# A change to a kernel

A Trainium2 kernel in Tile. Each change is traced through the code before it is run; then its result is given, and at the end why.

## The inputs

From the reference program:

~~~python
kernel_name = 'mk_decoder_postln_d4_seqx_r8_d4c26f'
~~~

The reference program's inputs, by name, type and shape:

~~~text
x: float32 [64, 64, 256]
ctx_2048: float32 [64, 64, 256]
mask_1xSxS2_ff0: float32 [1, 64, 64]
L0_attn_q_w: float32 [256, 256]
L0_attn_q_b: float32 [256]
L0_attn_k_w: float32 [16, 256]
L0_attn_k_b: float32 [16]
L0_attn_v_w: float32 [16, 256]
L0_attn_v_b: float32 [16]
L0_attn_o_w: float32 [256, 256]
L0_attn_o_b: float32 [256]
L0_ffn_wq_gate: int32 [704, 256]
L0_ffn_s_gate: float32 [704]
L0_ffn_wq_up: int32 [704, 256]
L0_ffn_s_up: float32 [704]
L0_ffn_wq_down: int32 [256, 704]
L0_ffn_s_down: float32 [256]
L1_attn_Wq: float32 [256, 2048]
L1_attn_bq: float32 [2048]
L1_attn_Wk: float32 [256, 128]
L1_attn_bk: float32 [128]
L1_attn_Wv: float32 [256, 128]
L1_attn_bv: float32 [128]
L1_attn_Wo: float32 [2048, 256]
L1_attn_bo: float32 [256]
L1_xattn_gamma: float32 []
L1_ffn_W_g: float32 [1024, 256]
L1_ffn_W_u: float32 [1024, 256]
L1_ffn_W_d: float32 [256, 1024]
L2_attn_w_qkv: float32 [768, 256]
L2_attn_w_swiglu: float32 [2048, 256]
L2_attn_w_out: float32 [256, 1024]
L2_xattn_w: float32 [256]
L2_xattn_u: float32 [256]
L2_ffn_weight: bfloat16 [256, 256]
L2_ffn_bias: bfloat16 [256]
L3_attn_Wq: float32 [256, 2048]
L3_attn_Wk: float32 [256, 2048]
L3_attn_Wv: float32 [256, 2048]
L3_attn_Wproj: float32 [2048, 256]
L3_attn_q_rms_w: float32 [128]
L3_attn_k_rms_w: float32 [128]
L3_attn_subln_w: float32 [128]
L3_xattn_Wq: float32 [256, 2048]
L3_xattn_bq: float32 [2048]
L3_xattn_Wk: float32 [256, 512]
L3_xattn_bk: float32 [512]
L3_xattn_Wv: float32 [256, 512]
L3_xattn_bv: float32 [512]
L3_xattn_Wo: float32 [2048, 256]
L3_xattn_qn_w: float32 [128]
L3_xattn_kn_w: float32 [128]
L3_ffn_w_fc: float32 [1024, 256]
L3_ffn_w_proj: float32 [256, 1024]
~~~

## The kernel

This version passes the check below. Parts that the changes do not touch are left out, as marked.

~~~python
import math
from contextlib import ExitStack
from types import SimpleNamespace
import concourse.bass as bass
import concourse.tile as tile
from concourse import bass_isa, mybir
from concourse.masks import make_identity
from concourse._compat import with_exitstack
F32 = mybir.dt.float32
BF16 = mybir.dt.bfloat16
FP8 = mybir.dt.float8e4
I32 = mybir.dt.int32
# ... lines 13 to 16 left out
P = 128
D = 256
S = 64
TG = 4
NTOK = TG * P
# ... lines 22 to 26 left out
class Linear:
    def __init__(self, dec, shared):
        self.dec, self.nc, nc = dec, dec.nc, dec.nc
# ... lines 30 to 32 left out
        self.bias = new([D], BF16, "l2_fb")
# ... lines 34 to 38 left out
        nc.vector.tensor_scalar(self.wq, w, rws, None, ALU.mult, saturate=False)
        self.cols = dec.small(dec.n_groups, "xmax", bufs=1)
    def all_max(self, col, tag):
        nc, dec = self.nc, self.dec
# ... lines 43 to 51 left out
    def scales(self):
        nc, dec = self.nc, self.dec
        col = dec.small(1, "xmax1", bufs=1)
        nc.vector.tensor_reduce(col, self.cols, AX.X, ALU.max)
        xs, self.rxs = self.all_max(col, "x")
        self.sc = dec.small(1, "xsws", bufs=1)
        nc.vector.tensor_tensor(self.sc, xs, self.ws, ALU.mult)
    def parts(self, g, pool, bank):
        nc, dec = self.nc, self.dec
        x, st = dec.X[g], {}
        def turn():
            st["ps"] = [dec.transpose4([x[:, t, c * P : (c + 1) * P] for t in range(TG)], "xt") for c in range(2)]
        def quantized():
            st["xq"] = pool.tile([P, 2, NTOK], FP8, tag="xq8", name="xq8", bufs=1)
            for c in range(2):
                nc.vector.tensor_scalar(st["xq"][:, c, :], st["ps"][c], self.rxs, None, ALU.mult, saturate=False)
        def tiles(t0):
            ps = bank("o8").rearrange("p (t d) -> p t d", t=2)
            for i in range(2):
                at = (t0 + i) * P
                for c in range(2):
                    nc.tensor.matmul(
                        ps[:, i, :], st["xq"][:, c, at : at + P], self.wq[:, c, :], start=c == 0, stop=c == 1
                    )
            y = pool.tile([P, 2, D], BF16, tag="y8", name="y8", bufs=1)
            nc.scalar.activation(y, ps, AF.Copy, scale=self.sc)
            nc.vector.tensor_tensor(y, y, self.bias.unsqueeze(1).broadcast_to([P, 2, D]), ALU.add)
            nc.vector.tensor_tensor(x[:, t0 : t0 + 2, :], y, x[:, t0 : t0 + 2, :], ALU.add)
        ends = dec.normalized_parts(x, x)
        return [turn, quantized, lambda: tiles(0), lambda: tiles(2), *ends]
    def first(self, pool, bank, fill):
# ... lines 83 to 89 stand in the diff
        mv = dec.smallp.tile([P, TG, 2], F32, tag="bnmv", name="bnmv", bufs=4)
        rstd, nb = dec.small(TG, "rstd", bufs=4), dec.small(TG, "nmr", bufs=4)
        def product(t):
            cols = slice(t * P, (t + 1) * P)
            for c in range(2):
# ... lines 95 to 101 left out
            nc.scalar.activation(y[:, t, :], self.banks[:, t % 2, :], AF.Copy, scale=self.sc)
        def rows(t):
            st = dec.smallp.tile([P, 6], F32, tag="bnst1", name="bnst1", bufs=4)
            r, b = rstd[:, t : t + 1], nb[:, t : t + 1]
            nc.vector.tensor_tensor(y[:, t, :], y[:, t, :], self.bias, ALU.add)
            nc.vector.tensor_tensor(x[:, t, :], y[:, t, :], x[:, t, :], ALU.add)
            nc.vector.bn_stats(st, x[:, t, :])
            nc.vector.bn_aggr(mv[:, t, :], st)
            dec.rsqrt(r, mv[:, t, 1:2], 1.0, 1e-5)
            nc.vector.scalar_tensor_tensor(b, mv[:, t, 0:1], -1.0, r, ALU.mult, ALU.mult)
# ... lines 112 to 124 stand in the diff
                self.dram[g, t, i] = dec.tc.dram_tile([P, 512], F32, name=f"l3x_kv{i}_{g}_{t}")
        self.units = list(self.dram)
        self.tiles = set(tiles)
    def load(self):
        self.w = self.dec.keys_values_weight("l3x_wkv0")
    def fill(self, n, pool, tag, bufs, banks, copy):
        dec = self.dec
        while n and self.units:
            n -= 1
            g, t, i = self.units.pop(0)
            ps = dec.bank("kv", bufs=banks)
            for c in range(2):
                dec.nc.tensor.matmul(
                    ps, dec.CT[g][:, c, t * P : (t + 1) * P], self.w[:, i, c, :], start=c == 0, stop=c == 1
                )
            out = pool.tile([P, 512], F32, tag=tag, name="kv", bufs=bufs)
            copy(out, ps)
            dec.nc.scalar.dma_start(out=self.dram[g, t, i], in_=out)
class L1Ffn:
    EPS = 1e-8
    def __init__(self, dec, shared):
        self.dec, self.nc, self.shared, self.state = dec, dec.nc, shared, {}
        self.ident = shared.tile([P, P], BF16, tag="ident", name="ident")
        self.nc.vector.tensor_copy(self.ident, dec.ident)
    def load(self):
        dec, names = self.dec, ("l1_wg", "l1_wu", "l1_wd")
# ... lines 151 to 154 left out
        for w, out, name in zip(self.raw, self.out, names):
            n = dec.ins[name].shape[1]
            dec.load(w.rearrange("p (c n) -> p c n", n=n), dec.ins[name].rearrange("(c p) n -> p c n", p=P))
            self.signs.append(out.rearrange("p (c n) -> p c n", n=n))
# ... lines 159 to 170 left out
    def quantize(self, g, pool=None):
        nc, dec, pool = self.nc, self.dec, pool or self.shared
# ... lines 173 to 176 left out
        st = {}
# ... lines 178 to 198 left out
    def turn(self, g, banks, row_banks, pool=None):
        nc, dec, pool = self.nc, self.dec, pool or self.shared
        xq, am = self.state[g]
        flat = lambda ps: ps if len(ps.shape) == 2 else ps.rearrange("p i n -> p (i n)")
        ps = flat(banks).bitcast(BF16).rearrange("p (c n) -> p c n", c=2)
        for c in range(2):
            for t in range(TG):
                nc.tensor.transpose(ps[:, c, t * P : (t + 1) * P], xq[:, t, c * P : (c + 1) * P], self.ident)
        xt = pool.tile([P, 2, NTOK], BF16, tag="xt", name="xt")
        nc.scalar.copy(xt, ps)
        ps = flat(row_banks)
        for t in range(TG):
            nc.tensor.matmul(
                ps[:, t * P : (t + 1) * P], am[:, t : t + 1].broadcast_to([P, P]), dec.ident, start=True, stop=True
            )
        rows = pool.tile([P, NTOK], F32, tag="rows", name="rows")
        nc.scalar.copy(rows, ps)
        self.state[g] = xt, rows, am
class Decoder:
# ... lines 218 to 220 left out
        self.n_groups = ins["x"].shape[0] // NTOK
        self.turn = 0
    def pool(self, ctx, name, bufs=2, **kw):
        return ctx.enter_context(self.tc.tile_pool(name=name, bufs=bufs, **kw))
    def copy(self, out, in_):
        self.turn ^= 1
        if self.turn:
            self.nc.scalar.copy(out, in_)
        else:
            self.nc.vector.tensor_copy(out, in_)
    def bank(self, name, tag="mm", bufs=4):
        return self.psum.tile([P, 512], F32, tag=tag, name=name, bufs=bufs)
    def small(self, n, tag, bufs=6):
        return self.smallp.tile([P, n], F32, tag=tag, name=tag, bufs=bufs)
    def rsqrt(self, out, in_, scale, eps):
        nc = self.nc
        nc.vector.tensor_scalar(out, in_, scale, eps, ALU.mult, ALU.add)
        n = out.shape[-1]
        nc.gpsimd.tensor_tensor(out, out, self.neg_half[:, :n], ALU.pow)
    def transpose4(self, in_blocks, name):
        ps = self.bank(name, tag="tr", bufs=2)
        for j, blk in enumerate(in_blocks):
            self.nc.tensor.transpose(ps[:, j * P : (j + 1) * P], blk, self.ident)
        return ps
    def transposed(self, src, pool, tag, bufs=None):
        xt = pool.tile([P, 2, NTOK], F32, tag=tag, name=tag, bufs=bufs)
        for c in range(2):
            ps = self.transpose4([src[:, t, c * P : (c + 1) * P] for t in range(TG)], tag)
            self.copy(xt[:, c, :], ps)
        return xt
    def mean_rstd(self, src, n_tiles, eps):
# ... lines 252 to 254 left out
        st = self.smallp.tile([P, n_tiles, 6 * parts], F32, tag="bnst", name="bnst", bufs=4)
        mv = self.smallp.tile([P, n_tiles, 2], F32, tag="bnmv", name="bnmv", bufs=4)
        for t in range(n_tiles):
            for i in range(parts):
                nc.vector.bn_stats(
                    st[:, t, 6 * i : 6 * i + 6], src[:, t, i * 512 : min(n, (i + 1) * 512)]
                )
            nc.vector.bn_aggr(mv[:, t, :], st[:, t, :])
        rstd = self.small(n_tiles, "rstd", bufs=4)
        self.rsqrt(rstd, mv[:, :, 1], 1.0, eps)
        return mv, rstd
    def layernorm(self, out, z, eps=1e-5):
        mv, rstd = self.mean_rstd(z, TG, eps)
        for t in range(TG):
# ... lines 269 to 274 stand in the diff
    def normalized_parts(self, out, z):
        nc, st = self.nc, {}
        def statistics():
            mv, rstd = self.mean_rstd(z, TG, 1e-5)
            st["mv"], st["rstd"] = mv, rstd
        def apply():
            nb = self.small(TG, "nmr", bufs=4)
            rstd = st["rstd"]
            nc.vector.scalar_tensor_tensor(nb, st["mv"][:, :, 0], -1.0, rstd, ALU.mult, ALU.mult)
            for t in range(TG):
                nc.scalar.activation(
                    out[:, t, :], z[:, t, :], AF.Identity, bias=nb[:, t : t + 1], scale=rstd[:, t : t + 1]
                )
        return [statistics, apply]
    def softmax_rows(self, p, scores, n, scale, sums):
        nc = self.nc
        nb = self.small(n, "nb", bufs=8)
        nc.vector.tensor_reduce(nb, scores, AX.X, ALU.max, negate=True)
        if scale != 1.0:
            nc.vector.tensor_scalar_mul(nb, nb, scale)
        for i in range(n):
            nc.scalar.activation(
# ... lines 297 to 299 left out
                bias=nb[:, i : i + 1],
                scale=scale,
                accum_out=sums[:, i : i + 1],
            )
    def pipeline(self, items, stages):
        state = {}
        for step in range(len(items) + len(stages) - 1):
            for s in reversed(range(len(stages))):
                i = step - s
                if 0 <= i < len(items):
                    state[i] = stages[s](*items[i], state.get(i))
                    if s == len(stages) - 1:
                        del state[i]
# ... lines 313 to 328 left out
    def add_row(self, ps, row, start=False, stop=True):
        self.nc.tensor.matmul(ps, self.ones_row, row, start=start, stop=stop)
    def run(self, layers):
        tc, nc, ctx = self.tc, self.nc, self.ctx
        self.const = self.pool(ctx, "const", 1)
        self.smallp = self.pool(ctx, "small", 4)
        self.xpool = self.pool(ctx, "xpool", 1)
        self.ring = self.pool(ctx, "ring", 8)
        self.X, self.CT, self.cns, self.l3_rows = [], [], [], []
        for g in range(self.n_groups):
            self.X.append(self.xpool.tile([P, TG, D], F32, tag=f"x{g}", name=f"x{g}"))
            self.CT.append(self.xpool.tile([P, 2, NTOK], F32, tag=f"ct{g}", name=f"ct{g}"))
# ... lines 341 to 345 left out
        steps = [
# ... lines 347 to 360 left out
    def load_context(self, g):
        rows = slice(g * NTOK, (g + 1) * NTOK)
# ... lines 363 to 367 left out
    def constants(self):
# ... lines 369 to 403 left out
        for r in range(4):
            rows = self.in8[r * 32 : (r + 1) * 32, :]
            keep(rows, [[-8, 4]], 0, 1, 0.0)
            keep(rows, [[8, 4]], 7, -1, 0.0)
    def tile_sum(self, state, g, t, z, a, b):
        nc = self.nc
        if t == 0:
            state[g, "mv"] = self.smallp.tile([P, TG, 2], F32, tag="bnmv", name="bnmv", bufs=4)
        st = self.smallp.tile([P, 6], F32, tag="bnst1", name="bnst1", bufs=4)
# ... lines 413 to 415 left out
    def group_end(self, state, g, x, z, parts=1):
        nc, mv = self.nc, state.pop((g, "mv"))
        rstd, nb = self.small(TG, "rstd", bufs=4), self.small(TG, "nmr", bufs=4)
        self.rsqrt(rstd, mv[:, :, 1], 1.0, 1e-5)
        def apply(ts):
            if ts[0] == 0:
                nc.vector.scalar_tensor_tensor(nb, mv[:, :, 0], -1.0, rstd, ALU.mult, ALU.mult)
            for i in ts:
                nc.scalar.activation(
                    x[:, i, :], z[:, i, :], AF.Identity, bias=nb[:, i : i + 1], scale=rstd[:, i : i + 1]
                )
        n = TG // parts
        return [lambda i=i: apply(range(i * n, i * n + n)) for i in range(parts)]
    def channel_attention(self, state, p_tile, vt_tile, z_tile, s_banks, o_bank):
        nc = self.nc
        half = lambda b: slice(b * S, (b + 1) * S)
        scale = 1.0 / 16.0
# ... lines 433 to 485 left out
    def l0_attn(self, ctx):
# ... lines 487 to 489 left out
        wk = ctx.enter_context(self.tc.tile_pool(name="l0a", bufs=2, reuse_waits="tile"))
# ... lines 491 to 499 left out
        half = lambda b: slice(b * S, (b + 1) * S)
        rows = lambda r: slice(32 * r, 32 * r + 32)
        wide = lambda a: a.unsqueeze(2).broadcast_to([P, 16, S])
        groups, state = {}, {}
        def prepare(g):
            xt = wk.tile([P, 2, NTOK], F32, tag="xt", name="xt", bufs=1)
            qT = wk.tile([P, 2, NTOK], F32, tag="qT", name="qT")
# ... lines 507 to 511 left out
            def turn():
                for c in range(2):
                    ps = self.transpose4([self.X[g][:, t, c * P : (c + 1) * P] for t in range(TG)], "xt")
                    nc.scalar.copy(xt[:, c, :], ps)
# ... lines 516 to 520 left out
            def keys_values():
# ... lines 522 to 528 left out
                vs = wk.tile([P, TG, 16], F32, tag="vs", name="vs")
# ... lines 530 to 540 left out
            def queries(h):
                if h == 0:
                    nc.gpsimd.tensor_tensor(xb, self.X[g], ob.unsqueeze(1).broadcast_to([P, TG, D]), ALU.add)
                else:
                    v, vs = groups.pop((g, "v"))
# ... lines 546 to 553 left out
        def scores(g, t):
            qT, kbd = groups[g][:2]
# ... lines 556 to 582 left out
        def turned(s):
            pts = []
            for h in range(2):
# ... lines 586 to 588 left out
                pt = wk.tile([P, 4, P], F32, tag="pt", name="pt", bufs=4)
# ... lines 590 to 616 left out
        tiles = [(g, t) for g in range(self.n_groups) for t in range(TG)]
# ... lines 618 to 622 left out
            lambda: wk.tile([P, 4, P], F32, tag="pt", name="pt", bufs=4)[:, :2].rearrange("p b (e s) -> p b e s", e=2),
# ... lines 624 to 637 left out
                    ended(*tiles[i - 4], state.pop((i - 4, "ps")))
# ... lines 639 to 661 left out
                    state[i - 3, "ps"] = output(*tiles[i - 3], state.pop((i - 3, "o")))
# ... lines 663 to 672 left out
        wk = ctx.enter_context(self.tc.tile_pool(name="l0b", bufs=2, reuse_waits="tile"))
# ... lines 674 to 696 left out
        state, ends = {}, []
# ... lines 698 to 705 left out
        def turn(g):
            xt = wk.tile([P, 2, NTOK], F32, tag="xt", name="xt")
            for c in range(2):
                ps = self.bank("xt", tag="gu", bufs=3)
                for t in range(TG):
                    nc.tensor.transpose(ps[:, t * P : (t + 1) * P], self.X[g][:, t, c * P : (c + 1) * P], self.ident)
                nc.vector.tensor_copy(xt[:, c, :], ps)
            state[g, "xt"] = xt
# ... lines 714 to 728 left out
                    self.psum.tile([P, 2, D], F32, tag="acc", name="acc", bufs=2) for _ in range(2)
# ... lines 730 to 787 left out
        wo, half, raw = self.l1w[2:]
# ... lines 789 to 798 left out
        nc, xt = self.nc, self.l1_xt[:, g % 2]
        for c, copy in enumerate((nc.vector.tensor_copy, nc.scalar.copy)):
# ... lines 801 to 807 left out
        wk = ctx.enter_context(self.tc.tile_pool(name="l1a", bufs=2, reuse_waits="tile"))
# ... lines 809 to 812 left out
        state, ends = {}, []
# ... lines 814 to 846 left out
            pt = wk.tile([P, TG, P], F32, tag="pt", name="pt")
# ... lines 848 to 866 left out
                    pss.append(self.psum.tile([P, 2, D], F32, tag="acc", name="o", bufs=2))
# ... lines 868 to 872 left out
                state[g, "mv"] = self.smallp.tile([P, TG, 2], F32, tag="bnmv", name="bnmv", bufs=4)
            for i in range(2):
                t = 2 * half + i
                st = self.smallp.tile([P, 6], F32, tag="bnst1", name="bnst1", bufs=4)
# ... lines 877 to 915 left out
    def l1_xattn(self, ctx, shared, later, first):
        nc, ins = self.nc, self.ins
        wk = self.pool(ctx, "l1x", 2)
        bank = lambda name: self.psum.tile([P, 2, D], F32, tag="b", name=name, bufs=8)
        gamma = self.spread(self.const, "l1_gamma", 1)
        scale = 1.0 / math.sqrt(8.0)
        NB = 4
# ... lines 923 to 942 left out
        state = {}
# ... lines 944 to 956 left out
        def scored(new, old, j, half):
# ... lines 958 to 966 left out
            for n in range(2):
# ... lines 968 to 971 left out
                for k, ps in enumerate(sks):
                    x_, c_, rows = xr[old % NB], cr[old % NB], group(rb + k)
# ... lines 974 to 1045 left out
        def normalized(g):
            z = state.pop((g, "z"))
            mv, rstd = self.mean_rstd(z, TG, 1e-5)
# ... lines 1049 to 1052 left out
        tiles = [(g, t) for g in range(self.n_groups) for t in range(TG)]
# ... lines 1054 to 1057 left out
        before, turn, wait, units = None, None, 0, 0
        first.load()
        ahead = first.weights() + first.quantize(0) + [lambda: first.turn(0, bank("xt"), bank("rows"))]
        with self.tc.manual_schedule(engines=engines):
            for step in range(n + 2):
# ... lines 1063 to 1081 left out
                turn = new
# ... lines 1083 to 1085 left out
    def quantized_rows(self, out, src, n_tiles, n, eps, work, levels):
        nc = self.nc
        mv, rstd = self.mean_rstd(src, n_tiles, eps)
# ... lines 1089 to 1093 left out
        nc.vector.tensor_reduce(am, work, AX.X, ALU.max, apply_absolute_value=True)
# ... lines 1095 to 1097 left out
        for t in range(n_tiles):
            w, st, rt = work[:, t, :], s[:, t : t + 1], am[:, t : t + 1]
# ... lines 1100 to 1106 left out
    def l1_ffn(self, ctx, shared, later, first):
        nc = self.nc
        HC = 8
        wk = ctx.enter_context(self.tc.tile_pool(name="l1f", bufs=2, reuse_waits="tile"))
        wg, wu, wd = first.signs
        state = first.state
        def hidden(g, i):
            xt, rows, _ = state[g]
# ... lines 1115 to 1127 left out
                    self.psum.tile([P, 2, D], F32, tag="acc", name="acc", bufs=2) for _ in range(2)
# ... lines 1129 to 1172 left out
    def l2_mix(self, ctx, linear):
        nc, ins = self.nc, self.ins
        EPS, HC, NB = 1.1920929e-07, 8, NTOK // S
        wk = self.pool(ctx, "l2m", 2)
# ... lines 1177 to 1189 left out
        fill = lambda n: context.fill(n, wk, "hid", 4, 3, nc.scalar.copy)
# ... lines 1191 to 1195 left out
        state = {}
# ... lines 1197 to 1215 left out
            xt = wk.tile([P, 2, NTOK], F32, tag="xt", name="xt")
# ... lines 1217 to 1268 left out
        def down(g, i):
# ... lines 1270 to 1272 left out
                    self.psum.tile([P, 2, D], F32, tag="acc", name="acc", bufs=2) for _ in range(2)
# ... lines 1274 to 1281 left out
            x, acc = self.X[g], state.pop((g, "acc"))
# ... lines 1283 to 1288 left out
        def recurrence(g):
# ... lines 1290 to 1300 left out
                pq = wk.tile([P, 2, NTOK], F32, tag="xt" if own else "pq", name="pq", bufs=2 if own else 1)
# ... lines 1302 to 1356 left out
            steps = [part for parts in zip(*halves) for half in parts for part in half]
            return steps, finish
        def mixing(g):
            def two(t):
                qkv(g, t)
                mixed(g, t - 1)
            return [
                lambda: start(g), lambda: qkv(g, 0), lambda: two(1), lambda: two(2), lambda: two(3),
# ... lines 1365 to 1369 left out
        with self.tc.manual_schedule(engines={mybir.EngineType.PE}):
            ended(mixing(0))
            slots = [(g, i) for g in range(self.n_groups) for i in range(HC)]
            parts, behind, done = [], [], []
            for n in range(len(slots) + 2):
                if n < len(slots):
                    g, i = slots[n]
                    if i == 0:
                        parts = mixing(g + 1) if g + 1 < self.n_groups else []
                    hidden(g, i)
                if n >= 2:
                    down(*slots[n - 2])
                    if slots[n - 2][1] == HC - 1:
                        g = slots[n - 2][0]
                        if g < self.n_groups - 1:
                            steps, before = recurrence(g)
                            if g < self.n_groups - 2:
                                steps += [lambda: None, lambda f=before: ended(f())]
                            behind += [(n + 2, part) for part in steps]
                if n == len(slots) - 1:
                    h = state[slots[n][0], "h", slots[n][1]]
                    nc.scalar.activation(self.small(1, "none", bufs=1), h[:, 0:1], AF.Exp, scale=0.0)
# ... lines 1392 to 1396 left out
                if parts:
                    parts.pop(0)()
            ended(part for _, part in behind)
        with self.tc.manual_schedule(engines={mybir.EngineType.PE, mybir.EngineType.DVE}):
# ... lines 1401 to 1414 stand in the diff
            outputs0()
            divided0()
            sums1()
            largest()
# ... lines 1419 to 1421 left out
    def head_rms(self, wk, ps, out, eps, tag):
# ... lines 1423 to 1426 left out
        r = self.small(4, "hr" + tag)
        nc.vector.tensor_reduce(r, sq, AX.X, ALU.add)
        self.rsqrt(r, r, 1.0 / P, eps)
        nc.vector.tensor_tensor(out, p3, r.unsqueeze(2).broadcast_to([P, 4, P]), ALU.mult)
    def heads_transposed(self, wk, src, tag, scale=None, bufs=2):
        ps = self.transpose4([src[:, h, :] for h in range(4)], tag)
        out = wk.tile([P, 4, P], F32, tag=tag, name=tag, bufs=bufs)
        flat = out.rearrange("p h t -> p (h t)")
        if scale is None:
            self.copy(flat, ps)
        else:
            nc = self.nc
            nc.scalar.activation(flat, ps, AF.Copy, scale=scale)
        return out
    def project(self, ps, lhs, w, cols, bias=None):
        for c in range(2):
            self.nc.tensor.matmul(ps, lhs(c), w(c, cols), start=c == 0, stop=c == 1 and bias is None)
        if bias is not None:
            self.add_row(ps, bias)
    def head_probs(self, wk, qT, kT, bias, kv_shared):
        nc = self.nc
        ps = self.bank("s")
        for h in range(4):
            k = kT if kv_shared else kT[:, h, :]
            nc.tensor.matmul(ps[:, h * P : (h + 1) * P], qT[:, h, :], k, start=True, stop=True)
# ... lines 1452 to 1459 left out
    def head_values(self, wk, s, sm, v, kv_shared):
        nc = self.nc
        pt = self.heads_transposed(wk, s, "pt")
        ps = self.bank("pv")
# ... lines 1464 to 1477 left out
    def head_units(self):
        return [(g, t, hb) for g in range(self.n_groups) for t in range(TG) for hb in range(4)]
    def big_weight(self, name):
        ws = []
        for i in range(2):
# ... lines 1483 to 1490 left out
            ws.append(w)
# ... lines 1492 to 1497 left out
    def distances(self, pool):
        nc = self.nc
        half = lambda b: slice(b * S, (b + 1) * S)
        dist = pool.tile([P, S], F32, tag="dist", name="dist", bufs=1)
        for b in range(2):
            nc.gpsimd.iota(
                dist[half(b)], pattern=[[1, S]], base=0, channel_multiplier=-1, allow_small_or_imprecise_dtypes=True
            )
        nc.vector.tensor_scalar_min(dist, dist, 0.0)
        bias = pool.tile([P, 16, S], F32, tag="bias", name="bias", bufs=1)
        start = 2.0 ** (-(2.0 ** -(math.log2(16) - 3)))
        for h in range(16):
            nc.vector.scalar_tensor_tensor(
                bias[:, h, :], dist, start * start**h, self.causal64, ALU.mult, ALU.add
            )
        return bias
    def l3_attentions(self, ctx, linear):
        wk = ctx.enter_context(self.tc.tile_pool(name="l3a", bufs=2, reuse_waits="tile"))
# ... lines 1516 to 1521 stand in the diff
            for i in range(2 * n + 3):
                at = lambda j: row[j] if 0 <= j < len(row) else (None, j)
                def do(stage, name, *a):
                    which, j = at(i - stage)
# ... lines 1526 to 1531 left out
                if i <= n:
                    do(2, "value")
                    do(1, "turn", 0)
                    if not turning:
                        do(0, "query", 0)
                    do(1, "turn", 1)
# ... lines 1538 to 1546 left out
                    if turning:
                        two.load_biases()
# ... lines 1549 to 1551 left out
                else:
                    do(2, "value")
                    if i == n + 1:
                        two.load_output()
                    do(1, "turn", 0)
                    do(0, "query", 0)
                    do(1, "key_turned")
                    do(1, "turn", 1)
                    queries = i % 2 or i >= 2 * n or two.ready(i - n)
# ... lines 1561 to 1564 left out
                    do(1, "scores")
                    do(2, "turned")
                    if queries:
                        do(0, "query", 1)
                    if not i % 2:
# ... lines 1570 to 1577 stand in the diff
        nc = self.nc
        EPS = 1e-5
        fill = lambda n: self.context.fill(n, wk, "q", 3, 2, nc.scalar.copy)
        qw, kw, sw = self.column("l3a_qw"), self.column("l3a_kw"), self.column("l3a_sw")
        both = wk.tile([P, 1], F32, tag="both", name="both", bufs=1)
        nc.vector.tensor_scalar(both, kw, qw, 1.0 / math.sqrt(P), ALU.mult, ALU.mult)
        half = lambda b: slice(b * S, (b + 1) * S)
        wide = lambda a, n: a.unsqueeze(2).broadcast_to([P, a.shape[1], n])
        xts, zs, state, accs = {}, {}, {}, {}
        def projected(i, w, u, tag, bufs):
            g, t, hb = steps[i]
            xt = xts[g]
            ps = self.bank("p", bufs=2)
            cols = slice((2 * hb + u) * 512, (2 * hb + u + 1) * 512)
            self.project(ps, lambda c: xt[:, c, t * P : (t + 1) * P], lambda c, n: w[c][:, n], cols)
            out = wk.tile([P, 4, P], F32, tag=tag, name=tag, bufs=bufs)
            self.copy(out.rearrange("p h d -> p (h d)"), ps)
# ... lines 1595 to 1599 left out
        def query(i, u):
            if u == 0:
                state[i, "r"] = self.small(8, "hrq")
# ... lines 1603 to 1605 left out
            self.rsqrt(r, r, 1.0 / P, EPS)
            state[i, "q", u] = q
        def key(i, u):
            k = projected(i, wkk, u, "k", 2)
            r = self.small(4, "hrk")
            squares(k, r)
            self.rsqrt(r, r, 1.0 / P, EPS)
            nc.gpsimd.tensor_tensor(k, k, wide(r, P), ALU.mult)
            state[i, "k", u] = k
        def value(i):
            for u in range(2):
# ... lines 1617 to 1623 stand in the diff
            kT = self.heads_transposed(wk, state.pop((i, "k", u)), "kT", both, bufs=3)
            state[i, "T", u] = qT, kT
        def scores(i):
            hb = steps[i][2]
            ps = self.bank("s", tag="s", bufs=1)
            for h in range(8):
                qT, kT = state[i, "T", h // 4]
                for b in range(2):
                    nc.tensor.matmul(
                        ps[half(b), h * S : (h + 1) * S], qT[:, h % 4, half(b)], kT[:, h % 4, half(b)],
# ... lines 1634 to 1637 left out
            nc.vector.tensor_tensor(s, s, bias[:, 8 * hb : 8 * hb + 8, :], ALU.add)
            m, sm = self.small(8, "mxx"), self.small(8, "smx")
# ... lines 1640 to 1645 left out
        def turned(i):
            s = state[i, "s"][0]
            ps = self.transpose4([s[:, 2 * j : 2 * j + 2, :].rearrange("p h k -> p (h k)") for j in range(4)], "pt")
            pt = wk.tile([P, 4, P], F32, tag="pt", name="pt")
            self.copy(pt.rearrange("p j q -> p (j q)"), ps)
            state[i, "pt"] = pt
        def values(i):
            pt, sm = state.pop((i, "pt")), state.pop((i, "s"))[1]
            pss = [self.bank("y", tag="y", bufs=2) for _ in range(2)]
            for j in range(4):
                for b in range(2):
                    for h2 in range(2):
                        h = 2 * j + h2
                        v = state[i, "v", h // 4][0 if b == h2 else 1]
                        nc.tensor.matmul(
                            pss[h2][half(b), j * P : (j + 1) * P], pt[half(h2), j, half(b)], v[half(h2), h % 4, :],
# ... lines 1662 to 1665 left out
            for h2 in range(2):
# ... lines 1667 to 1670 left out
                ys.append(y)
# ... lines 1672 to 1679 left out
        def outputs_turned(i):
            state[i, "yt"] = [self.heads_transposed(wk, y, "yt", bufs=2) for y in state.pop((i, "y"))]
        def output(i):
            g, t, hb = steps[i]
            yts = state.pop((i, "yt"))
            if hb == 0:
                accs[g, t] = self.bank("acc", tag="acc", bufs=1)
            acc = accs[g, t]
            for h in range(8):
                n = 8 * hb + h
                nc.tensor.matmul(
                    acc[:, :D], yts[h % 2][:, h // 2, :], wp[n // 8][:, (n % 8) * D : (n % 8 + 1) * D],
                    start=n == 0, stop=n == 15,
                )
            if hb == 1:
                x, z = self.X[g], zs[g]
                nc.vector.tensor_tensor(z[:, t, :], acc[:, :D], x[:, t, :], ALU.add)
                if t == TG - 1:
                    self.layernorm(x, z)
        def start(i):
            g, t, hb = steps[i]
            if (t, hb) == (0, 0):
                if g + 1 < self.n_groups:
                    ahead[:] = linear.parts(g + 1, wk, bank)
                zs[g] = wk.tile([P, TG, D], F32, tag="z", name="z", bufs=1)
            if g == 0 and hb == 0:
                ps = self.transpose4([self.X[0][:, t, c * P : (c + 1) * P] for c in range(2)], "xt")
# ... lines 1707 to 1714 stand in the diff
                    ahead.pop(0)()
            if (t, hb) == (TG - 1, 0) and g + 1 < self.n_groups:
                xts[g + 1] = self.transposed(self.X[g + 1], wk, "xt")
        ahead, bank = [], lambda name: self.bank(name, bufs=2)
        linear.first(wk, bank, fill)
        (wq, wkk), wv, wp = self.l3a_qk, self.big_weight("l3a_wv"), self.big_weight("l3a_wproj")
        bias = self.distances(wk)
        xts[0] = wk.tile([P, 2, NTOK], F32, tag="xt", name="xt")
        return SimpleNamespace(
            start=start, value=value, turn=turn, query=query, outputs_turned=outputs_turned, key=key,
            turned=turned, scores=scores, output=output, values=values, end=end,
        )
    def l3_xattn(self, wk, steps):
# ... lines 1728 to 1741 left out
        def load_biases():
            both_ = wk.tile([P, 2, 512], F32, tag="bias", name="biases", bufs=1)
# ... lines 1744 to 1748 left out
        half = lambda b: slice(b * S, (b + 1) * S)
        xts, zs, tiles, state, context = {}, {}, {}, {}, self.context
# ... lines 1751 to 1762 left out
        def biased(i, name, bias):
            t = state.pop((i, name))
            flat = t.rearrange("p h d -> p (h d)")
            nc.gpsimd.tensor_tensor(flat, flat, bias, ALU.add)
            return t
        def projected(lhs, w, cols, bias, tag, bufs):
# ... lines 1769 to 1771 left out
            nc.vector.tensor_tensor(out.rearrange("p h d -> p (h d)"), ps, bias, ALU.add)
            return out
        def query(i, u):
            g, t, hb = steps[i]
            if u == 0:
                state[i, "r"] = self.small(8, "hrq")
                if hb == 0:
# ... lines 1779 to 1782 left out
                    r = self.small(4, "hrk")
# ... lines 1784 to 1786 left out
            cols = slice((2 * hb + u) * 512, (2 * hb + u + 1) * 512)
            q = projected(
                lambda c: xts[g][:, c, t * P : (t + 1) * P], lambda c, n: w.q[c][:, n], cols, w.bq[:, cols], "q", 3
# ... lines 1790 to 1792 left out
        def late(i):
            g, t, hb = steps[i]
            if hb == 0:
                if ready(i):
                    v = biased(i, "v", w.bv)
                else:
                    v = projected(cs(g, t), lambda c, n: w.kv[:, 1, c, n], slice(0, 512), w.bv, "v", 2)
                vs = wk.tile([P, 4, P], F32, tag="vs", name="vs")
                for b in range(2):
# ... lines 1802 to 1808 stand in the diff
                tiles[g, t, "k"] = self.heads_transposed(wk, state.pop((i, "k")), "kT", both, bufs=3)
        def scores(i):
            g, t, hb = steps[i]
            kT, qT, r = tiles[g, t, "k"], [state.pop((i, "T", u)) for u in range(2)], state.pop((i, "r"))
            ps = self.bank("s", tag="s", bufs=1)
            for h in range(8):
                for b in range(2):
                    nc.tensor.matmul(
                        ps[half(b), h * S : (h + 1) * S], qT[h // 4][:, h % 4, half(b)], kT[:, 2 * hb + h // 4, half(b)],
# ... lines 1818 to 1823 left out
            m, sm = self.small(8, "mxx"), self.small(8, "smx")
# ... lines 1825 to 1827 left out
            nc.vector.tensor_reduce(sm, s, AX.X, ALU.add)
            nc.vector.reciprocal(sm, sm)
            nc.gpsimd.tensor_tensor(s, s, wide(sm), ALU.mult)
            state[i, "s"] = s
        def turned(i):
# ... lines 1833 to 1839 stand in the diff
            pt, (v, vs) = state.pop((i, "pt")), tiles[g, t, "v"]
            pss = [self.bank("y", tag="y", bufs=2) for _ in range(2)]
            for u in range(2):
                for b in range(2):
                    for h2 in range(2):
                        out = pss[h2].rearrange("p (u j b q) -> p u j b q", u=2, j=2, b=2)
                        nc.tensor.matmul(
                            out[:, u, :, b, :], (v if b == h2 else vs)[half(h2), 2 * hb + u, :],
                            pt[half(h2), 2 * u : 2 * u + 2, half(b)], start=True, stop=True,
                        )
            yts = []
            for h2 in range(2):
                yt = wk.tile([P, 4, P], F32, tag=("y", "yt")[h2], name="yt", bufs=2)
                self.copy(yt.rearrange("p j q -> p (j q)"), pss[h2])
                yts.append(yt)
            state[i, "yt"] = yts
        def output(i):
            g, t, hb = steps[i]
            yts = state.pop((i, "yt"))
            if hb == 0:
                tiles[g, t, "acc"] = self.bank("acc", tag="acc", bufs=1)
            acc = tiles[g, t, "acc"]
            for h in range(8):
                n = 8 * hb + h
                nc.tensor.matmul(
                    acc[:, :D], yts[h % 2][:, h // 2, :], w.o[n // 8][:, (n % 8) * D : (n % 8 + 1) * D],
                    start=n == 0, stop=n == 15,
                )
# ... lines 1868 to 1883 stand in the diff
                ahead.extend(self.l3_prepare(len(self.l3_rows)))
            if ahead:
                ahead.pop(0)()
        ahead = []
        cs = lambda g, t: lambda c: self.CT[g][:, c, t * P : (t + 1) * P]
        return SimpleNamespace(
            load=load, load_biases=load_biases, load_output=load_output, rows=rows, turn=turn, query=query,
            late=late, ready=ready, key_turned=key_turned, turned=turned, scores=scores, output=output, values=values, end=end,
        )
    def ternary(self, name):
# ... lines 1894 to 1897 left out
        col, gam = self.small(1, "tcol", bufs=2), self.small(1, "tgam", bufs=2)
        nc.vector.tensor_reduce(col, w, AX.X, ALU.add, apply_absolute_value=True)
        nc.gpsimd.partition_all_reduce(gam, col, P, bass_isa.ReduceOp.add)
        nc.vector.tensor_scalar_mul(gam, gam, 1.0 / (P * WCOLS))
        thr = self.small(2, "tthr", bufs=2)
# ... lines 1903 to 1910 left out
    def l3_quantized(self, out, src, n):
        nc, st = self.nc, {}
        def statistics():
            mv, rstd = self.mean_rstd(src, n, 1e-6)
            nb = self.small(n, "nmr", bufs=4)
            nc.vector.scalar_tensor_tensor(nb, mv[:, :, 0], -1.0, rstd, ALU.mult, ALU.mult)
            st["nb"], st["rstd"] = nb, rstd
        def normalized(ts):
            for t in ts:
                nc.scalar.activation(
                    out[:, t, :], src[:, t, :], AF.Identity, bias=st["nb"][:, t : t + 1], scale=st["rstd"][:, t : t + 1]
                )
        def clipped():
            am, s = self.small(n, "am"), self.small(n, "qs")
# ... lines 1925 to 1931 left out
        half = (n + 1) // 2
        return [statistics, lambda: normalized(range(half)), lambda: normalized(range(half, n)), clipped]
    def l3_prepare(self, g):
        rows = self.CT[g].rearrange("p c n -> p (c n)").rearrange("p (t d) -> p t d", t=TG)
        self.l3_rows.append(rows)
        return self.l3_quantized(rows, self.X[g], TG)
    def l3_turn_first(self, c):
        if c < 2:
            self.l3_first = self.CT[self.n_groups - 1]
            rows = self.l3_rows[0]
            ps = self.transpose4([rows[:, t, c * P : (c + 1) * P] for t in range(TG)], "xt")
            self.nc.scalar.copy(self.l3_first[:, c, :], ps)
    def l3_ffn(self, ctx):
        nc = self.nc
        HID = 1024
        wfc, gfc = self.ternary("l3f_wfc")
        wpr, gpr = self.ternary("l3f_wproj")
# ... lines 1949 to 1960 stand in the diff
            for i in range(2):
                ps = self.bank("h")
                for c in range(2):
                    nc.tensor.matmul(
# ... lines 1965 to 1967 left out
                nc.scalar.activation(h[:, 0, i * 512 : (i + 1) * 512], ps, AF.Gelu, scale=gfc)
# ... lines 1969 to 1972 left out
        def turned(h):
            ht = wk.tile([P, 8, P], F32, tag="ht", name="ht")
            for i in range(2):
                ps = self.transpose4([h[:, 0, (4 * i + j) * P : (4 * i + j + 1) * P] for j in range(4)], "ht")
                nc.scalar.copy(ht[:, 4 * i : 4 * i + 4, :].rearrange("p j t -> p (j t)"), ps)
            return ht
        def output(g, t, ht):
            x = self.X[g]
            ps = self.bank("o", tag="acc", bufs=2)
# ... lines 1982 to 1985 left out
            mv, rstd = self.mean_rstd(z, 1, 1e-5)
            nc.vector.tensor_scalar(x[:, t, :], z[:, 0, :], mv[:, 0, 0:1], rstd, ALU.subtract, ALU.mult)
        tiles = [(g, t) for g in range(self.n_groups) for t in range(TG)]
        n = len(tiles)
        with self.tc.manual_schedule(engines={mybir.EngineType.PE}):
            for g in range(len(self.l3_rows), AHEAD):
                for part in self.l3_prepare(g):
                    part()
            groups[0] = self.l3_first
            parts, hts = [], {}
            for i in range(n + 3):
                for j in range(i - 3, i - 2 if i < n else min(i - 1, n)):
                    if j in state:
                        hts[j] = turned(state.pop(j))
                if i < n:
# ... lines 2001 to 2009 stand in the diff
                    parts.pop(0)()
@with_exitstack
def decoder_kernel(ctx: ExitStack, tc: tile.TileContext, ins, out, layers):
    Decoder(ctx, tc, ins, out).run(layers)
def _laid_out(i):
    import numpy as np
    row = lambda a: a.reshape(1, -1)
    cols = lambda a: a.reshape(-1, P).T
    T = np.transpose
    tokens = i["x"].shape[0] * i["x"].shape[1]
    return {
        "x": i["x"].reshape(tokens, D),
        "ctx": i["ctx_2048"].reshape(tokens, D),
        "ctxT": T(i["ctx_2048"].reshape(tokens, D)),
        "mask": i["mask_1xSxS2_ff0"].reshape(S, S),
        "l0_qw": T(i["L0_attn_q_w"]),
        "l0_kw": np.concatenate([T(i["L0_attn_k_w"])] * 8, axis=1),
        "l0_vw": T(i["L0_attn_v_w"]),
        "l0_ow": T(i["L0_attn_o_w"]),
# ... lines 2029 to 2032 left out
        "l0_wg": T(i["L0_ffn_wq_gate"]),
        "l0_sg": row(i["L0_ffn_s_gate"]),
        "l0_wu": T(i["L0_ffn_wq_up"]),
        "l0_su": row(i["L0_ffn_s_up"]),
        "l0_wd": T(i["L0_ffn_wq_down"]),
# ... lines 2038 to 2046 left out
        "l1_wg": T(i["L1_ffn_W_g"]),
# ... lines 2048 to 2092 left out
~~~

## The check

Each version is built for the chip and then run in the instruction-level simulator with its race detector on. The run must end, and the outputs must be finite and agree with the reference within bounds. A version can fail by a data race, a semaphore race, a deadlock, NaN or inf, wrong values, a read of memory that it has not written, or a refusal by the build. The simulator fills memory that was never written with NaN and refuses most reads of bytes that still belong to an earlier tile. Tile gives a tile its slot at its first write; tiles of one tag take their slots in the order in which the code first writes them, while other ready work may be reordered; a deadlock over slots is found when the kernel is built.

## Change 1, to the kernel above

~~~diff
--- before.py
+++ after.py
@@ -83,7 +83,7 @@
         nc, dec = self.nc, self.dec
         x = dec.X[0]
         ps = [dec.transpose4([x[:, t, c * P : (c + 1) * P] for t in range(TG)], "xt") for c in range(2)]
-        fill(5)
+        fill(6)
         self.scales()
         xq = pool.tile([P, 2, NTOK], FP8, tag="xq8", name="xq8", bufs=1)
         y = pool.tile([P, TG, D], BF16, tag="s", name="y8f")
@@ -112,13 +112,13 @@
             nc.scalar.activation(x[:, t, :], x[:, t, :], AF.Identity, bias=b, scale=r)
         for t in range(TG):
             product(t)
-        fill(2)
+        fill(4)
         for t in range(TG):
             rows(t)
 class ContextRows:
     def __init__(self, dec):
         self.dec = dec
-        tiles = [(g, t) for g in range(dec.n_groups) for t in range(TG)][3::2][:14]
+        tiles = [(g, t) for g in range(dec.n_groups) for t in range(TG)][1::2]
         self.dram = {}
         for g, t in tiles:
             for i in range(2):
@@ -269,6 +269,19 @@
             self.nc.vector.tensor_scalar(
                 out[:, t, :], z[:, t, :], mv[:, t, 0:1], rstd[:, t : t + 1], ALU.subtract, ALU.mult
             )
+    def tile_normalized(self, z, x, a):
+        nc = self.nc
+        st = self.smallp.tile([P, 6], F32, tag="bnst1", name="bnst1", bufs=4)
+        mv = self.smallp.tile([P, TG, 2], F32, tag="bnmv", name="bnmv", bufs=4)[:, 0]
+        r, b = (self.small(TG, tag, bufs=4)[:, 0:1] for tag in ("rstd", "nmr"))
+        nc.vector.tensor_tensor(z, a, x, ALU.add)
+        nc.vector.bn_stats(st, z)
+        nc.vector.bn_aggr(mv, st)
+        self.rsqrt(r, mv[:, 1:2], 1.0, 1e-5)
+        def apply():
+            nc.vector.scalar_tensor_tensor(b, mv[:, 0:1], -1.0, r, ALU.mult, ALU.mult)
+            nc.scalar.activation(x, z, AF.Identity, bias=b, scale=r)
+        return apply
     def normalized(self, out, z):
         for part in self.normalized_parts(out, z):
             part()
@@ -1401,14 +1414,14 @@
             fill(3)
             statistics, apply, largest = before()
             statistics()
-            fill(1)
+            fill(2)
             (keys0, keys1, *factors, sums0, outputs0, divided0, sums1, outputs1, divided1), finish = recurrence(
                 self.n_groups - 1
             )
             keys0()
             keys1()
             ended(factors)
-            fill(17)
+            fill(15)
             self.l3a_qk.append(self.big_weight("l3a_wk"))
             sums0()
             apply()
@@ -1516,6 +1529,7 @@
         steps = [(g, t, hb) for g in range(self.n_groups) for t in range(TG) for hb in range(2)]
         n = len(steps)
         none = lambda *a: None
+        self.row_ends = []
         with self.tc.manual_schedule(engines={mybir.EngineType.PE}):
             one, two = self.l3_attn(wk, steps, linear), self.l3_xattn(wk, steps)
             row = [(one, i) for i in range(n)] + [(two, i) for i in range(n)]
@@ -1570,8 +1584,10 @@
                         do(0, "late")
                     do(2, "values")
                 do(0, "end")
-                if i == n - 2:
-                    two.rows(0)
+                while self.row_ends:
+                    self.row_ends.pop(0)()
+                if i in (n - 3, n - 2):
+                    two.rows(0, i - n + 3)
                 if i == n - 1:
                     two.load()
     def l3_attn(self, wk, steps, linear):
@@ -1617,7 +1633,8 @@
                 v = projected(i, wv, u, "v", 2)
                 vs = wk.tile([P, 4, P], F32, tag="vs", name="vs")
                 for b in range(2):
-                    nc.sync.dma_start(out=vs[half(b)], in_=v[half(1 - b)])
+                    eng = nc.scalar if i >= len(steps) - 3 else nc.sync
+                    eng.dma_start(out=vs[half(b)], in_=v[half(1 - b)])
                 state[i, "v", u] = v, vs
         def turn(i, u):
             qT = self.heads_transposed(wk, state.pop((i, "q", u)), "qT", bufs=3)
@@ -1707,8 +1724,8 @@
                 self.copy(xts[0][:, :, t * P : (t + 1) * P], ps[:, :D].rearrange("p (c n) -> p c n", c=2))
         def end(i):
             g, t, hb = steps[i]
-            if i < len(wp):
-                nc.scalar.activation(wp[i], wp[i], AF.Copy, scale=sw)
+            if i in (1, 2):
+                nc.scalar.activation(wp[i - 1], wp[i - 1], AF.Copy, scale=sw)
             if ahead:
                 ahead.pop(0)()
                 if len(ahead) == 5:
@@ -1802,7 +1819,11 @@
                     nc.sync.dma_start(out=vs[half(b)], in_=v[half(1 - b)])
                 tiles[g, t, "v"] = v, vs
         def turn(i, u):
-            state[i, "T", u] = self.heads_transposed(wk, state.pop((i, "q", u)), "qT", bufs=3)
+            ps = self.transpose4([state[i, "q", u][:, h, :] for h in range(4)], "qT")
+            qT = wk.tile([P, 4, P], F32, tag="qT", name="qT", bufs=3)
+            nc.scalar.copy(qT.rearrange("p h t -> p (h t)"), ps)
+            del state[i, "q", u]
+            state[i, "T", u] = qT
         def key_turned(i):
             g, t, hb = steps[i]
             if hb == 0:
@@ -1833,7 +1854,7 @@
             s = state.pop((i, "s"))
             ps = self.transpose4([s[:, 2 * j : 2 * j + 2, :].rearrange("p h k -> p (h k)") for j in range(4)], "pt")
             pt = wk.tile([P, 4, P], F32, tag="pt", name="pt")
-            self.copy(pt.rearrange("p j q -> p (j q)"), ps)
+            nc.scalar.copy(pt.rearrange("p j q -> p (j q)"), ps)
             state[i, "pt"] = pt
         def values(i):
             g, t, hb = steps[i]
@@ -1868,16 +1889,16 @@
             if hb == 1:
                 if t == 0:
                     zs[g] = wk.tile([P, TG, D], F32, tag="z", name="z", bufs=1)
-                x, z = self.X[g], zs[g]
-                nc.vector.tensor_tensor(z[:, t, :], acc[:, :D], x[:, t, :], ALU.add)
-                if t == TG - 1:
-                    self.layernorm(x, z)
-        def rows(g):
-            xts[g] = self.transposed(self.X[g], wk, "xt")
+                self.row_ends.append(self.tile_normalized(zs[g][:, t, :], self.X[g][:, t, :], acc[:, :D]))
+        def rows(g, c):
+            if c == 0:
+                xts[g] = wk.tile([P, 2, NTOK], F32, tag="xt", name="xt")
+            ps = self.transpose4([self.X[g][:, t, c * P : (c + 1) * P] for t in range(TG)], "xt")
+            nc.scalar.copy(xts[g][:, c, :], ps)
         def end(i):
             g, t, hb = steps[i]
-            if (t, hb) == (TG - 1, 0) and g + 1 < self.n_groups:
-                rows(g + 1)
+            if t == TG - 1 and g + 1 < self.n_groups:
+                rows(g + 1, hb)
             if hb == 1 and i + 1 < len(steps) and ready(i + 1):
                 loaded(i + 1)
             if len(steps) - i in (12, 8):
@@ -1949,12 +1970,11 @@
         AHEAD = 2
         wk = self.pool(ctx, "l3f", 2)
         groups, state = {}, {}
-        def turn(g):
-            xt = wk.tile([P, 2, NTOK], F32, tag="xt", name="xt")
-            for c in range(2):
-                ps = self.transpose4([self.l3_rows[g][:, t, c * P : (c + 1) * P] for t in range(TG)], "xt")
-                nc.scalar.copy(xt[:, c, :], ps)
-            groups[g] = xt
+        def turn(g, c):
+            if c == 0:
+                groups[g] = wk.tile([P, 2, NTOK], F32, tag="xt", name="xt")
+            ps = self.transpose4([self.l3_rows[g][:, t, c * P : (c + 1) * P] for t in range(TG)], "xt")
+            nc.scalar.copy(groups[g][:, c, :], ps)
         def hidden(g, t):
             xt = groups[g]
             h = wk.tile([P, 1, HID], F32, tag="h", name="h", bufs=4)
@@ -2001,9 +2021,9 @@
                     g, t = tiles[i]
                     if t == 0 and g + AHEAD < self.n_groups:
                         parts += self.l3_prepare(g + AHEAD)
-                    if t == TG - 1 and g + 1 < self.n_groups:
-                        turn(g + 1)
                     state[i] = hidden(g, t)
+                    if t >= TG - 2 and g + 1 < self.n_groups:
+                        turn(g + 1, t - TG + 2)
                 if i >= 3:
                     output(*tiles[i - 3], hts.pop(i - 3))
                 if parts:
~~~

### Trace

1. Hunks in order.
- `Linear.first`: `fill(5)` becomes 6, `fill(2)` becomes 4; tag "q", `bank("kv", bufs=2)`.
- `ContextRows`: the tile list goes from `[3::2][:14]` to `[1::2]`; DRAM tiles, `units`, `tiles`.
- New `tile_normalized`: tags bnst1, bnmv, rstd, nmr (bufs 4); `apply` is deferred.
- `l2_mix`: `fill(1)` becomes 2, `fill(17)` becomes 15; tag "hid".
- `l3_attentions`: `row_ends` drained after `end`; `two.rows` split over i = n-3 and n-2.
- `l3_attn.value`: the `vs` DMAs of the last 3 steps move to the scalar queue.
- `l3_attn.end`: `wp` scaling moves from steps 0, 1 to steps 1, 2.
- `l3_xattn.turn` and `turned`: copies fixed to ScalarE.
- `l3_xattn.output`, `rows`, `end`: LayerNorm per tile; `xt` in two halves.
- `l3_ffn.turn`: two halves, placed after `hidden`.

2. Sizes. The reference name suggests 2048 context tokens, giving n_groups = 4, 16 tiles and n = 32. Then `[3::2]` yields 7 tiles and `[:14]` cuts nothing. With 8 groups `[3::2]` yields 15 tiles, cut to 14, so 28 units. The old printed fills are 3+1+17+5+2 = 28, which matches 8 groups exactly. So step 2's first figure is corrected: n_groups = 8, 32 tiles, n = 64.

3. Are all units filled? The new list `[1::2]` has 16 tiles, so 32 units. The new printed fills are 3+2+15+6+4 = 30. That leaves two units, (7,3,0) and (7,3,1), since `self.units.pop(0)` takes them in order. `self.tiles = set(tiles)` still holds (7,3).
The old sum equals 28 only if no hidden `fill` call exists; a hidden call would have been surplus, since `while n and self.units` tolerates that. Lines 1392-1396, 1419-1421 and 95-101 are left out and could hold further calls. The bodies of `ready` and `loaded` (1751-1762) are also left out.

4. Following tile (7,3), the last tile: steps 62 and 63 of `two`. `end(61)` has hb == 1 and runs `if ... ready(i + 1): loaded(i + 1)`. `late(62)` takes `biased(i, "v", w.bv)` when `ready(i)` holds and projects from `CT` otherwise. `self.tiles` has no printed reader, and its evident consumer is `ready`. The old `[:14]` made the tile count equal the printed fills, which is needed only when `ready` tests membership in `tiles`, not the state of `units`. On that reading `loaded(62)` DMAs from `dram[7,3,0]` and `dram[7,3,1]`, and the only printed writer is `dma_start(out=self.dram[g, t, i], in_=out)` inside `fill`. That line is never reached for those two keys in 30 trips.

5. Which fill sites are inside the diff's reach? The `fill` lambda of `l3_attn` (`self.context.fill(n, wk, "q", 3, 2, ...)`) is passed to `linear.first(wk, bank, fill)`. The printed stages start, end, key, value and turn do not call it. Lines 95-101 are inside `product(t)`, which runs four times, so a call there without a condition on `t` would add a multiple of 4. A surplus of 2 in the old code would come from, for example, a call in the `l2_mix` tail, and would make the new sum exactly 32. The count of 30 is 2 short of such a total, which is consistent with either a hidden `fill(2)` or a shortfall. In the old code a hidden 2 would mean 30 slots for 28 units, while 15 tiles (30 units) were available without `[:14]`. The explicit cut to 14 therefore argues for 28 slots and against a hidden call.

6. `wp` scaling. In `end(1)` `wp[0]` is scaled, in `end(2)` `wp[1]`. Is `wp[0]` read before it is scaled? The loop runs to `2 * n + 3`, and `value` and `turned` sit at stage 2, so `output` is plausibly at stage 3. The call line is left out. At stage 3, `output(0)` runs at i = 3 and reads `wp[0]` (n // 8 = 0), after `end(1)`. `output(1)` runs at i = 4 and reads `wp[1]`, after `end(2)`. At stage 2 the order would still hold: `output(0)` at i = 2, `output(1)` at i = 3. Each half is scaled exactly once.

7. `two.rows(0, i - n + 3)` gives c = 0 at i = 61 and c = 1 at i = 62. `X[0]` was finished by `one.output(7)` long before. Slots of tag "xt" (bufs 2): `xts[7]` of `one` is made at step (6,3,0) = 54 and `xts[6]` is last read near step 57. The write at i = 61 takes that freed slot, so no cycle forms. The first read is `two.query(0)` at i = 64, after both halves.

8. `two.end`: `rows(g + 1, hb)` runs at (3,0) and (3,1), i.e. steps 8g+6 and 8g+7. The first read of `xts[g+1]` is `query(8g+8)`, one loop trip later. `X[g+1]` is first overwritten by `apply` after `output(8g+9)`, which comes after both transposes. For g = 7 the guard `g + 1 < self.n_groups` stops the call.

9. `tile_normalized`. `z = a + x` has one PSUM input on VectorE, which is legal. `mv` is `[P,2]`, and `r`, `b` are `[P,1]`. `rsqrt` reads `neg_half[:, :1]` on GpSimd from SBUF. The activation has the form used in `Linear.rows`, with `b` written by `apply` just before it. The drain follows `do(0, "end")` in the same trip, including the trips beyond 2n, where `end` is empty but the `while` still runs; so `mv` and `r` are held for less than one trip against 4 slots. Tag "z" has bufs 1: `apply(g,3)` is traced before `output(g+1,0)` writes the new tile.

10. Does `l3_prepare` read `X[g]` too early? It is queued in `two.end` at steps 52 and 56 for groups 0 and 1, long finished. It overwrites `CT[0]` and `CT[1]`, whose last reads are also past. `l3_turn_first` overwrites `CT[7]`; its call site is left out.

11. `vs` on the scalar queue: a plain SBUF-to-SBUF copy without cast, which the Trainium skill page "DMA: Bandwidth & Descriptors" allows from ACT as HWDGE. Tile generates its semaphores. The fixed `nc.scalar.copy` calls read PSUM and write fp32 SBUF; they only alter the alternation of `self.turn`.

12. `l3_ffn`: `turn(g+1, 0)` at t = 2 and `turn(g+1, 1)` at t = 3, both before `hidden(g+1, 0)`. `l3_rows[g+1]` needs four parts: they are queued at tile (g-1, 0) and popped one per trip, finishing at (g-1, 3). Group 1 is prepared ahead. With bufs 2, `groups[g-1]` is released by the time of the write.

13. Space: only DRAM grows, by 4 tiles; SBUF tags keep their sizes.

14. Weighing. Steps 6 to 12 close. The open item is the fill count: 30 printed writes against 32 listed units. If no hidden call supplies two more, `loaded(62)` reads unwritten DRAM on every schedule, which is met before any NaN reaches the output. The exact old match of 28 favours the shortfall; hidden lines could close it. The forecast is a read of unwritten memory, with a pass as the second possibility.

Verdict before the run: it reads memory that it has not written, or goes out of bounds (chance of passing: 40 in 100).

### Result

The version produced NaN or inf.

~~~text
NonfiniteError: l3x_kv0_7_3_14169 has 65536 nan elements, 100%
~~~

## Trying a fix

Steps 3 and 4 found it: `l3x_kv0_7_3` in the message is `dram[7, 3, 0]`, the 31st of 32 units, while the fills total 30. All 65536 elements, 128 by 512, are unwritten. Two trips are missing; `fill(17)` restores them where 17 already ran.

~~~diff
--- before.py
+++ after.py
@@ -1422,5 +1422,5 @@
             keys1()
             ended(factors)
-            fill(15)
+            fill(17)
             self.l3a_qk.append(self.big_weight("l3a_wk"))
             sums0()
~~~

The printed fills become 3 + 2 + 17 + 6 + 4 = 32, so both `(7, 3, 0)` and `(7, 3, 1)` are written before their loads. The same site held 17 trips before the change, with the same tags and buffers, so space stays equal. The remaining risk is a fault in the split transposes or the per-tile LayerNorm which the NaN hid; steps 6 to 12 found none in the printed lines. Chance of passing: 85 in 100.

The patched version passed the check.

The run confirms that two more trips fill every listed unit; it was not run on a chip. The patch cures the fault and keeps all 16 tiles. It gives up the cut from 17 to 15 in `l2_mix`, one changed line. Raising `fill(4)` in `Linear.first` to 6 would give the same sum, untested. That the two units have "their loads" is a guess at the left-out body of `loaded`. The other hunks passed together; none was run alone.

## Why change 1 failed

The rule comes from the code: every DRAM tile listed in `ContextRows` must be written by `fill` before it is read, and `while n and self.units` stops quietly whether or not units remain. Before the change, `[3::2][:14]` held the list to 28 units against 3+1+17+5+2 = 28 trips.

A chip would be harmed too (not run): the last tile's attention would likely use whatever bytes those DRAM tiles held.

The trace in hindsight. Step 3 decided it, with its count of trips against units. Step 2's first figure of 4 groups is false, and the step corrects it itself; the tile name, with g = 7, agrees with 8. Step 14 named the fault but forecast the wrong kind of failure: the unwritten data was reported as NaN in the DRAM tile itself, not as a refused read.

The doubt of steps 3 and 5 about a hidden `fill` is settled as far as it matters: the 31st unit was unwritten at 30 printed trips, and the patched version passes at 32. Step 4 guessed that `ready` follows `tiles`; no run tested that alone. Steps 6 and 10 rested on left-out call sites; the patched version keeps those lines and passes in the simulator.

To carry over. When a change resizes a list of precomputed tiles or the `fill(n)` calls that drain it, add up the calls and compare the sum with the number of units. Any unit left over is still listed for its reader and has no writer.
